# A change to a kernel

A Trainium2 kernel in raw Bass. Each change is traced through the code before it is run; then its result is given, and at the end why.

## The inputs

The reference program's inputs, by name, type and shape:

~~~text
x: float32 [50000, 256]
src: int32 [25000]
dst: int32 [25000]
edge_attr_256: float32 [25000, 256]
edge_attr_64: float32 [25000, 64]
L0_gnn_W1: float32 [256, 256]
L0_gnn_b1: float32 [256]
L0_gnn_gamma: float32 [256]
L0_gnn_beta: float32 [256]
L0_gnn_W2: float32 [256, 256]
L0_gnn_b2: float32 [256]
L0_gnn_eps: float32 [1]
L1_gnn_u: float32 [64, 128]
L1_gnn_W1: float32 [448, 512]
L1_gnn_b1: float32 [512]
L1_gnn_W2: float32 [512, 256]
L1_gnn_b2: float32 [256]
L2_gnn_W: float32 [256, 256]
L2_gnn_attn_l: float32 [8, 32]
L2_gnn_attn_r: float32 [8, 32]
L3_gnn_W: float32 [256, 256]
L3_gnn_att_src: float32 [4, 64]
L3_gnn_att_dst: float32 [4, 64]
L3_gnn_bias: float32 [256]
~~~

## The kernel

This version passes the check below. Parts that the changes do not touch are left out, as marked.

~~~python
import numpy as np
import concourse.bass as bass
from concourse import mybir
from contextlib import ExitStack
class Step:
    def __init__(self, s, b, n):
        self.s, self.b, self.n = s, b, n
    def plus(self, d):
        t = self.b + d
        return Step(self.s + d, t % 2, self.n + t // 2)
    def known(self):
        return isinstance(self.s, int)
# ... lines 13 to 23 left out
class Beat:
# ... lines 25 to 31 left out
    def slot(self, n):
        return self.i % n
    def turn(self, n):
        return self.m * (self.period // n) + self.i // n
# ... lines 36 to 46 left out
class Signal:
    def __init__(self, sem, base=0):
        self.sem, self.base = sem, base
    def after(self, n):
        return Signal(self.sem, self.base + n)
def wait(eng, signal, value):
    if isinstance(value, int) and value <= 0:
        return
    if isinstance(signal, Signal):
        eng.wait_ge(signal.sem, signal.base + value)
    else:
        eng.wait_ge(signal, value)
def gnn_program(nc, x, src, dst, ea256, ea64,
# ... lines 60 to 66 left out
    P = 128
    N, D = x.shape
    E, DE = ea64.shape
    HID = w1_1.shape[1]
    H2, H3 = al_2.shape[0], as_3.shape[0]
    FH = D // P
    KH = HID // P
    J = 4
# ... lines 75 to 91 left out
    TW = D + AW
# ... lines 93 to 103 left out
    WC = D + 2 * H3
    def node_view(t, k, cols=slice(None), start=0):
# ... lines 106 to 113 left out
    with ctx:
        def sb(name, shape, dt=F32):
            return ctx.enter_context(nc.sbuf_tensor(name, shape, dt))
        def sem(name):
            return ctx.enter_context(nc.semaphore(name))
# ... lines 119 to 188 left out
        psum = ctx.enter_context(nc.psum_tensor("psum", [P, 8, 512], F32))
# ... lines 190 to 256 left out
        def p1_sync(sp):
# ... lines 258 to 263 left out
            for i in range(0, NFILL, FILL):
                sp.dma_start(t0[i:i + FILL, :, :].rearrange("k p c -> p k c"),
                             zero[:, 0:3 * TW0].rearrange("p (a c) -> p a c", a=1).to_broadcast([P, FILL, 3 * TW0])).then_inc(s_c["fill0"], 16)
            sp.wait_ge(q["pad"], 7)
            sp.dma_start(fe_d.rearrange("(p c) a -> p (c a)", p=P), FE[:, :]).then_inc(s_c["fe"], 16)
        def p1_act_loads():
            loads = [(W1a[:, :, :], w1_0.rearrange("(f p) d -> p f d", p=P)),
# ... lines 271 to 278 left out
                     (b2a[:, :], b2_0.rearrange("(a d) -> a d", a=1).to_broadcast([P, D])),
                     (b2b[:, :], b2_1.rearrange("(a d) -> a d", a=1).to_broadcast([P, D])),
                     (bias3[:, :], bias_3.rearrange("(a d) -> a d", a=1).to_broadcast([P, D])),
                     (onepe[:, :], eps_0.rearrange("(a d) -> a d", a=1).to_broadcast([P, 1])),
# ... lines 283 to 288 left out
            for L, vs in ((2, (al_2, ar_2)), (3, (as_3, ad_3))):
                for i, v in enumerate(vs):
                    loads.append((att[L][:, i, :], v.rearrange("h d -> (h d)").rearrange("(a n) -> a n", a=1).to_broadcast([P, D])))
# ... lines 292 to 303 left out
        def p1_scalar(act):
            def load(k):
                b = k.slot(NX)
# ... lines 307 to 319 left out
            def body(k):
# ... lines 321 to 326 left out
                for j in range(J):
# ... lines 328 to 330 left out
                    act.activation(comb[:, k.slot(NC), j, :], psum[:, 2 + j, 0:TW0], ACT.Copy).then_inc(q["comb"], 1)
            for s in range(ES):
                body(beat(s, UNROLLED))
            for f in range(FH):
                act.wait_ge(q["wt"], f + 1)
                act.activation(Wg[3][:, f, 0:D], psum[:, 4 + f, 0:D], ACT.Copy, scale=0.5).then_inc(s_c["wg3"], 1)
# ... lines 337 to 339 left out
        def p1_gpsimd(pool):
# ... lines 341 to 384 left out
            done = first
            for s in range(ES):
                due = min(J * ES, first - (-(J * ES - first) * s // (ES - 9)))
                for i in range(done, due):
                    gather(i)
                done = due
                scatter(s)
            assert done == J * ES
            pool.wait_ge(q["scat"], 16 * J * ES)
        def p1_vector(v):
# ... lines 395 to 399 left out
            def first(k):
                wait(v, q["srow"], k.s - 1)
                wait(v, q["same"], J * (k.s - 1))
                v.tensor_scalar(srcF[:, k.slot(2), :], srcI[:, k.s, :], 0.0, None, ALU.add).then_inc(q["srcF"], 1)
            first(beat(0, UNROLLED))
            def body(k):
                b = k.slot(2)
# ... lines 407 to 416 left out
                for j in range(J):
                    v.wait_ge(q["same"], J * k.s + j + 1)
                    v.tensor_tensor_reduce(out=junk[j], in0=same[b][j], in1=psum[:, 6, (J - 1 - j) * P:J * P], scale=1.0, scalar=0.0,
# ... lines 420 to 426 left out
                v.wait_ge(e1_ea[k.slot(NX)], 32 * (k.turn(NX) + 1))
                for j in range(J):
                    v.tensor_tensor(out=msg[:, k.slot(NX), j, 0:D], in0=raw(k.s, j), in1=eat[:, k.slot(NX), j, :], op=ALU.mult).then_inc(q["msg"], 1)
# ... lines 430 to 447 left out
            starts = firF.rearrange("p (c h j) -> p c h j", h=1, j=J).to_broadcast([P, CS, H2, J])
# ... lines 449 to 483 left out
        def p1_tensor(pe):
            pe.wait_ge(s_c["id"], 8)
            def rows(k):
                pe.wait_ge(q["srcF"], k.s + 1)
                wait(pe, q["same"], J * (k.s - 1))
                b = k.slot(2)
                for j in range(J):
                    last = pe.matmul(psum[:, b, j * P:(j + 1) * P], srcF[:, b, j:j + 1].to_broadcast([P, P]), ident[:, :],
                                     start=True, stop=True)
                last.then_inc(q["srow"], 1)
            rows(beat(0, UNROLLED))
            def body(k):
                if live(k.plus(1), ES):
                    rows(k.plus(1))
                pe.wait_ge(q["msg"], J * (k.s + 1))
                for j in range(J):
                    wait(pe, q["comb"], J * (k.s - 1) + j + 1)
                    for i in range(j, J):
                        last = pe.matmul(psum[:, 2 + j, 0:TW0], same[k.slot(2)][i][:, j * P:(j + 1) * P], msg[:, k.slot(NX), i, :],
# ... lines 503 to 515 left out
            pe.matmul(psum[:, 7, 0:P], dF[:, C - 1:C].to_broadcast([P, P]), ident[:, :], start=True, stop=True).then_inc(q["row"], 1)
# ... lines 517 to 531 left out
        p2 = {k: sem(f"p2_{k}") for k in ("h", "tr", "hT", "mm", "h1", "st", "fin", "sq")}
# ... lines 533 to 537 left out
        def p2_sync(sp):
            r = p2
            def store(k):
                sp.wait_ge(r["h1"], FH * (k.s + 1))
                sp.dma_start(h1_d[k.s, :, :, :], h1[:, k.slot(4), :, :]).then_inc(n_w[k.slot(4)], 16)
            def body(k):
                b = k.slot(4)
# ... lines 545 to 547 left out
                a, n = node_view(tab0, k, slice(0, D))
# ... lines 549 to 559 left out
        def p2_vector(v):
            r = p2
            def h(k):
                b = k.slot(4)
                v.wait_ge(n_x[b], 16 * (k.turn(4) + 1))
                v.wait_ge(n_t[b], 16 * (k.turn(4) + 1))
                wait(v, r["tr"], k.s - 1)
                v.scalar_tensor_tensor(out=p2h[:, k.slot(2), :, :], in0=p2x[:, b, :, :], scalar=onepe[:, 0:1], in1=p2a[:, b, :, :],
# ... lines 568 to 570 left out
            def body(k):
                if live(k.plus(2), NS):
                    h(k.plus(2))
                for g in range(FH):
                    v.wait_ge(r["h1"], FH * k.s + g + 1)
                    a = h1[:, k.slot(4), g, :]
# ... lines 577 to 608 left out
        def p2_gpsimd(pool):
            pool.tensor_copy(blank[:, :, 0:D], bias3.rearrange("p (a d) -> p a d", a=1).to_broadcast([P, J, D])).then_inc(s_c["blank"], 1)
# ... lines 611 to 620 left out
        def p2_scalar(act):
            r = p2
            def evac(k):
                b = k.slot(2)
                act.wait_ge(r["tr"], k.s + 1)
                wait(act, r["mm"], FH * (k.s - 1))
                for f in range(FH):
                    act.activation(hT[:, b, f, :], psum[:, 2 * b + f, :], ACT.Copy).then_inc(r["hT"], 1)
            evac(beat(0, 4))
            def body(k):
                if live(k.plus(1), NS):
                    evac(k.plus(1))
                wait(act, n_w[k.slot(4)], 16 * k.turn(4))
                wait(act, r["st"], FH * (k.s - 3))
                for g in range(FH):
                    act.wait_ge(r["mm"], FH * k.s + g + 1)
                    act.activation(h1[:, k.slot(4), g, :], psum[:, 4 + 2 * k.slot(2) + g, :], ACT.Identity, bias=colv[:, 0, g:g + 1]).then_inc(r["h1"], 1)
            run_beats(act, NS, body, 4)
        def p2_tensor(pe):
            r = p2
            def tr(k):
                b = k.slot(2)
# ... lines 643 to 649 left out
            def body(k):
                b = k.slot(2)
# ... lines 652 to 655 left out
                for g in range(FH):
# ... lines 657 to 659 left out
                    last.then_inc(r["mm"], 1)
# ... lines 661 to 669 left out
        class Norm:
# ... lines 671 to 691 left out
            def scale(self, v, k, r, y):
# ... lines 693 to 735 left out
        def p3_loads(sp, k):
# ... lines 737 to 742 left out
            a, n = node_view(tab0, k, slice(D, TW0))
# ... lines 744 to 787 left out
        def p3_gpsimd(pool):
            def xb(k):
                pool.wait_ge(p3_x[k.b], 16 * (k.n + 1))
                pool.tensor_tensor(out=p3x[:, k.b, :, :], in0=p3x[:, k.b, :, :],
                                   in1=b2a[:, :].rearrange("p (a d) -> p a d", a=1).to_broadcast([P, J, D]), op=ALU.add).then_inc(p3["xb"], 1)
            def x1_b(k):
                pool.wait_ge(lnA.s["y"], J * (k.s + 1))
                wait(pool, lnB.s["y"], J * (k.s - 1))
                pool.tensor_tensor(out=x1b[:, k.b, :, :], in0=x1[:, k.b, :, :],
                                   in1=b2b[:, :].rearrange("p (a d) -> p a d", a=1).to_broadcast([P, J, D]), op=ALU.add).then_inc(p3["x1b"], 1)
# ... lines 798 to 840 left out
        def p3_scalar(act):
            def y(k):
                act.wait_ge(p3_h[k.b], 16 * (k.n + 1))
                wait(act, p3["mmA"], J * k.s)
                for f in range(FH):
                    act.activation(p3y[:, f, :], p3h[:, k.b, f, :], ACT.Relu, bias=bnB[:, f:f + 1], scale=bnA[:, f:f + 1]).then_inc(p3["y"], 1)
            def evac(k):
                for f in range(FH):
                    act.wait_ge(p3["tr"], (FH + 1) * k.s + f + 1)
                    act.activation(x1T[:, f, :], psum[:, BT, :], ACT.Copy).then_inc(p3["T"], 1)
                act.wait_ge(p3["tr"], (FH + 1) * (k.s + 1))
                act.activation(eT, psum[:, BT, :], ACT.Copy).then_inc(p3["T"], 1)
# ... lines 853 to 857 left out
            def lone_rows(k):
# ... lines 859 to 861 left out
                for j in range(J):
                    act.activation(x3d[:, k.b, j, :], x2[:, k.b, j, :], ACT.Identity, bias=zero[:, 0:1], scale=lonec[:, k.b, j:j + 1]).then_inc(lonely["lrow"], 1)
# ... lines 864 to 877 left out
        def p3_vector(v):
            def first(k):
# ... lines 880 to 885 left out
                v.tensor_tensor(out=em[:, k.b, :, :, :], in0=p3e[:, k.b, :, 0:DE].rearrange("p j (a d) -> p j a d", a=1).to_broadcast([P, J, 2, DE]),
                                in1=rc.rearrange("p (j a d) -> p j a d", a=1, d=1).to_broadcast([P, J, 2, DE]), op=ALU.mult).then_inc(p3["em"], 1)
# ... lines 888 to 896 left out
                lnA.scale(v, k, rA, x1[:, k.b, :, :])
# ... lines 898 to 1001 left out
        def heads(a, H):
            return a.rearrange("p (h a) -> p h a", a=1).to_broadcast([P, H, D // H])
# ... lines 1004 to 1007 left out
        def cols(h):
            return slice(1 + 2 * h, 3 + 2 * h)
        def pair(s, h):
            return slice(bank(s, 2 * h), bank(s, 2 * h) + 2)
        last, cur = slice(0, J), slice(1, J + 1)
# ... lines 1013 to 1016 left out
        SC3, MC3, WC3 = D, D + H3, WC
# ... lines 1018 to 1058 left out
        e2 = {k: Signal(sem(f"e2_{k}")) for k in
              ("tab", "rowd", "zero", "head", "hrow", "ev", "chain", "eL", "M", "d", "w", "s", "tail", "cf", "B", "A", "S", "xc",
               "mn", "ex", "u", "r", "nm", "end", "spread", "top", "wx", "wT", "old", "z", "wf", "new", "fix", "fixed")}
        e2.update(tr=Signal(p2["tr"], NS), mm=Signal(p2["mm"], FH * NS), st=Signal(lnA.s["st"], J * NS), mv=Signal(lnA.s["mv"], J * NS),
                  ve=Signal(lnA.s["ve"], NS), rs=Signal(lnA.s["rs"], NS), y=Signal(lnA.s["y"], J * NS))
        e2_gs = [Signal(e1_xg[b], 16 * J * sum(min(GRP, ES - GRP * h) for h in range(b, -(-ES // GRP), NGR))) for b in range(NG)]
        e2_gd = [Signal(n_x[b], 16 * USES[b]) for b in range(NG)]
        e2_xl = [Signal(n_t[b], 16 * USES[b]) for b in range(NG)]
        e2_rw = [Signal(n_w[b], 16 * USES[b]) for b in range(NG)]
        e2_sc = [Signal(s_xd[b], XD3[b]) for b in range(NG)]
# ... lines 1069 to 1146 left out
        def e2_tensor(pe):
            def tr(s, j):
# ... lines 1149 to 1153 left out
                for i, a in enumerate((xs2, xd2)):
                    for f in range(FH):
                        done = pe.transpose(psum[:, j % 2, (2 * i + f) * P:(2 * i + f + 1) * P], a[:, s % NG, j, f * P:(f + 1) * P], ident[:, :])
                done.then_inc(e2["tr"].sem, 1)
            def mm(s, j):
# ... lines 1159 to 1166 left out
                for f in range(FH):
                    done = pe.matmul(o[:, D + H2:D + 2 * H2], xT2[:, j % 2, 2 + f, :], Wg[2][:, f, D + H2:D + 2 * H2], start=(f == 0), stop=(f == FH - 1))
                done.then_inc(e2["mm"].sem, 1)
            pe.matmul(psum[:, 7, 0:P], dF[:, 0:1].to_broadcast([P, P]), ident[:, :], start=True, stop=True).then_inc(e2["rowd"].sem, 1)
            tr(0, 0)
            for s in range(CS):
                for j in range(J):
# ... lines 1174 to 1177 left out
                    mm(s, j)
            wait(pe, e2["end"], 2)
            for h in range(H2):
                done = pe.matmul(psum[:, h // 4, (h % 4) * P:(h % 4 + 1) * P], endrow2[:, MC2 + h:MC2 + h + 1].to_broadcast([P, P]), ident[:, :],
                                 start=True, stop=True)
            done.then_inc(e2["spread"].sem, 1)
            wait(pe, e2["wx"], 1)
            for h in range(H2):
                done = pe.transpose(psum[:, F0 + h // 4, (h % 4) * P:(h % 4 + 1) * P], zb2[:, h, :], ident[:, :])
            done.then_inc(e2["spread"].sem, 1)
# ... lines 1188 to 1190 left out
            for h in range(H2):
                done = pe.matmul(psum[:, F0 + 3, h:h + 1], wT2[:, h, :], endrow2[:, SC2 + h:SC2 + h + 1], start=True, stop=True)
            done.then_inc(e2["spread"].sem, 1)
        def e2_scalar(act):
            def ev(s, j):
                wait(act, e2["tr"], J * s + j + 1)
                wait(act, e2["mm"], J * s + j - 1)
                act.activation(xT2[:, j % 2, :, :], psum[:, j % 2, :].rearrange("p (i n) -> p i n", n=P), ACT.Copy).then_inc(e2["ev"].sem, 1)
# ... lines 1199 to 1202 left out
            def tail(s):
                wait(act, e2["s"], s + 1)
                wait(act, e2_rw[s % NG], 16 * (s // NG))
                act.activation(row2[:, s % NG, :, D:TW].rearrange("p j (t h) -> p t j h", t=2),
                               ms2[:, s % 2, :, :, 1:J + 1].rearrange("p t h j -> p t j h"), ACT.Copy).then_inc(e2["tail"].sem, 1)
            def relu_exp(n, rows, out, u):
                wait(act, e2["u"], u)
                act.activation(out, rows, ACT.Relu, scale=-1.0).then_inc(e2["mn"].sem, 1)
                wait(act, e2["mn"], n + 1)
                act.activation(out, out, ACT.Exp, scale=-1.0).then_inc(e2["ex"].sem, 1)
            def normed(s):
# ... lines 1214 to 1216 left out
                for j in range(J):
                    act.activation(y2[:, s % NG, j, :], rr2[:, s % 2, j, :], ACT.Identity, bias=nm2[:, s % 2, j:j + 1],
                                   scale=rs2[:, s % 2, j:j + 1]).then_inc(e2["y"].sem, 1)
# ... lines 1220 to 1237 left out
            act.activation(wT2, psum[:, F0:F0 + H2 // 4, :].rearrange("p a (h n) -> p (a h) n", n=P), ACT.Copy).then_inc(e2["wT"].sem, 1)
# ... lines 1239 to 1243 left out
        def e2_vector(v):
# ... lines 1245 to 1273 left out
            ends = lastF.rearrange("p (c h j) -> p c h j", h=1, j=J).to_broadcast([P, CS, H3, J])
# ... lines 1275 to 1286 left out
            def chain(s):
# ... lines 1288 to 1290 left out
                for h in range(2):
                    wait(v, e2["mm"], J * s + 2 * h + 2)
# ... lines 1293 to 1335 left out
            def sums_rows(s):
# ... lines 1337 to 1345 left out
                v.tensor_tensor(out=cf2, in0=ww2[:, 2 * b:2 * b + 2, :, cur],
                                in1=inv2.rearrange("p (a h) j -> p a h j", a=1).to_broadcast([P, 2, H2, J]), op=ALU.mult).then_inc(e2["cf"].sem, 1)
                wait(v, e2["cf"], 3 * s + 2)
                for h in range(2):
                    v.tensor_tensor(out=tB2[:, 2 * h:2 * h + 2, :].rearrange("p j (h c) -> p j h c", h=H2),
                                    in0=psum[:, pair(s, h), 0:D].rearrange("p j (h c) -> p j h c", h=H2),
                                    in1=cf2[:, 1, :, 2 * h:2 * h + 2].rearrange("p h (j a) -> p j h a", a=1).to_broadcast([P, 2, H2, D // H2]), op=ALU.mult).then_inc(e2["B"].sem, 1)
# ... lines 1353 to 1358 left out
                wait(v, e2["mm"], J * (s + 1))
# ... lines 1360 to 1370 left out
                    v.tensor_tensor(out=row2[:, c, j, 0:D], in0=row2[:, c, j, 0:D], in1=tB2[:, j, :], op=ALU.add).then_inc(e2["S"].sem, 1)
# ... lines 1372 to 1382 left out
            v.tensor_tensor(out=zb2, in0=psum[:, 0:H2 // 4, :].rearrange("p a (h n) -> p (a h) n", n=P),
                            in1=CT[2][:, :].rearrange("p (a n) -> p a n", a=1).to_broadcast([P, H2, P]), op=ALU.add).then_inc(e2["top"].sem, 1)
# ... lines 1385 to 1387 left out
            v.tensor_tensor(out=zb2, in0=zb2, in1=mx2.rearrange("p (h a) -> p h a", a=1).to_broadcast([P, H2, P]), op=ALU.subtract).then_inc(e2["top"].sem, 1)
# ... lines 1389 to 1404 left out
            v.tensor_tensor(out=wf2, in0=wf2, in1=sn2.rearrange("p (a h) -> p a h", a=1).to_broadcast([P, 2, H2]), op=ALU.mult).then_inc(e2["new"].sem, 1)
# ... lines 1406 to 1456 left out
        done2 = dict(zero=5, head=16, tr=J * CS, ev=J * CS, mm=J * CS, chain=CHAIN * CS, eL=3 * CS, M=2 * CS, d=2 * CS, w=CS, s=CS, tail=CS,
                     cf=3 * CS, B=2 * CS, A=J * CS, S=J * CS, end=2, spread=3, top=3, wx=1, wT=1, old=16, z=2, wf=1, new=13, fix=1, fixed=32)
        e3 = {k: e2[k].after(n) for k, n in done2.items()}
        e3.update({k: Signal(sem(f"e3_{k}")) for k in ("self", "ws", "om", "full")})
# ... lines 1461 to 1463 left out
        NXT, NTT = 8, 4
        l_x = [e2_rw[b].after(16 * turns(b)) for b in range(NG)] + [Signal(sem(f"l_x{b}")) for b in range(NXT - NG)]
# ... lines 1466 to 1508 left out
        def e3_tensor(pe):
            def tr(s, i):
# ... lines 1511 to 1515 left out
                for n, a in enumerate((xs3[:, s % NG, i, :], xd3[:, s % NG, J - 1 - i, :])):
                    for f in range(FH):
                        done = pe.transpose(psum[:, i % 2, (2 * n + f) * P:(2 * n + f + 1) * P], a[:, f * P:(f + 1) * P], ident[:, :])
                done.then_inc(e3["tr"].sem, 1)
            def mm(s, i):
# ... lines 1521 to 1526 left out
                for f in range(FH):
                    done = pe.matmul(o[:, D + H3:D + 3 * H3], xT3[:, i % 2, 2 + f, :], Wg[3][:, f, D + H3:D + 3 * H3], start=(f == 0), stop=(f == FH - 1))
                done.then_inc(e3["mm"].sem, 1)
            tr(0, 0)
            for s in range(CS):
                for i in range(J):
# ... lines 1533 to 1536 left out
                    mm(s, i)
            HD = D // H3
            wait(pe, e3["end"], 3)
            for h in range(H3):
                done = pe.matmul(psum[:, 0, h * P:(h + 1) * P], endrow3[:, MC3 + h:MC3 + h + 1].to_broadcast([P, P]), ident[:, :],
                                 start=True, stop=True)
            done.then_inc(e3["spread"].sem, 1)
            wait(pe, e3["wx"], 1)
            for h in range(H3):
                done = pe.transpose(psum[:, F0, h * P:(h + 1) * P], zb3[:, h, :], ident[:, :])
            done.then_inc(e3["spread"].sem, 1)
# ... lines 1548 to 1552 left out
            for h in range(H3):
                done = pe.matmul(psum[:, F0 + 2, D + h:D + h + 1], wT3[:, h, :], endrow3[:, WC3 + h:WC3 + h + 1], start=True, stop=True)
            done.then_inc(e3["spread"].sem, 1)
        def e3_scalar(act):
            def ev(s, i):
                wait(act, e3["tr"], J * s + i + 1)
                wait(act, e3["mm"], J * s + i - 1)
                act.activation(xT3[:, i % 2, :, :], psum[:, i % 2, :].rearrange("p (i n) -> p i n", n=P), ACT.Copy).then_inc(e3["ev"].sem, 1)
# ... lines 1561 to 1564 left out
            def tail(s):
                wait(act, e3["om"], s + 1)
                wait(act, e3_sc[s % NG], 16 * J * (s // NG))
                act.activation(fin3[:, s % NG, :, D:D + 3 * H3].rearrange("p j (t h) -> p t j h", t=3),
                               ms3[:, s % 2, :, :, 1:J + 1].rearrange("p t h j -> p t j h"), ACT.Copy).then_inc(e3["tail"].sem, 1)
# ... lines 1570 to 1582 left out
            act.activation(wT3, psum[:, F0, :].rearrange("p (h n) -> p h n", n=P), ACT.Copy).then_inc(e3["wT"].sem, 1)
            wait(act, e3["z"], 2)
            act.activation(wf3, df3, ACT.Exp).then_inc(e3["wf"].sem, 1)
        def e3_vector(v):
# ... lines 1587 to 1589 left out
            def chain(s):
                b, g = s % 2, CS - 1 - s
                tops = ms3[:, b, 1, :, :]
                for h in range(2):
                    wait(v, e3["mm"], J * s + 2 * h + 2)
# ... lines 1595 to 1630 left out
            def biased(s):
# ... lines 1632 to 1634 left out
                v.tensor_tensor(out=fin3[:, c, :, 0:D], in0=row3[:, s % 2, :, :], in1=bias3[:, :].rearrange("p (a d) -> p a d", a=1).to_broadcast([P, J, D]),
                                op=ALU.add).then_inc(e3["full"].sem, 1)
            def sums_rows(s):
                b = s % 2
                sums, omega = ms3[:, b, 0, :, :], ms3[:, b, 2, :, :]
                share = cf3[:, b, :, :, :]
# ... lines 1641 to 1648 left out
                v.tensor_tensor(out=share[:, :, :, cur], in0=ww3[:, b, 0:2, :, cur], in1=inv3.rearrange("p (a h) j -> p a h j", a=1).to_broadcast([P, 2, H3, J]),
# ... lines 1650 to 1652 left out
                for h in range(2):
                    v.tensor_tensor(out=tB3[:, 2 * h:2 * h + 2, :].rearrange("p j (h c) -> p j h c", h=H3),
                                    in0=psum[:, pair(s, h), 0:D].rearrange("p j (h c) -> p j h c", h=H3),
                                    in1=share[:, 1, :, 1 + 2 * h:3 + 2 * h].rearrange("p h (j a) -> p j h a", a=1).to_broadcast([P, 2, H3, D // H3]), op=ALU.mult).then_inc(e3["B"].sem, 1)
                    if h == 0:
                        v.tensor_tensor(out=share[:, 0, :, cur], in0=share[:, 0, :, cur], in1=sums[:, :, last], op=ALU.mult).then_inc(e3["cf"].sem, 1)
                wait(v, e3["cf"], 3 * s + 3)
                wait(v, e3["full"], s - 1)
                for j in range(J):
                    prev = row3[:, b, j - 1, :] if j else row3[:, 1 - b, J - 1, :]
                    wait(v, e3["S"], J * s + j)
                    v.tensor_tensor(out=split(row3[:, b, j, :], H3), in0=split(prev, H3), in1=heads(share[:, 0, :, 1 + j], H3), op=ALU.mult).then_inc(e3["A"].sem, 1)
                    if j == 0:
                        wait(v, e3["ws"], 2 * s + 2)
                        scan(v, omega, share[:, 0, :, :], om3[:, b, :, :], ALU.mult, ALU.add).then_inc(e3["om"].sem, 1)
                    wait(v, e3["A"], J * s + j + 1)
                    wait(v, e3["B"], 2 * s + j // 2 + 1)
                    v.tensor_tensor(out=row3[:, b, j, :], in0=row3[:, b, j, :], in1=tB3[:, j, :], op=ALU.add).then_inc(e3["S"].sem, 1)
            for s in range(CS):
                chain(s)
                if s > 0:
                    biased(s - 1)
                sums_rows(s)
            biased(CS - 1)
            lastrow = fin3[:, (CS - 1) % NG, J - 1, :]
            wait(v, e3["full"], CS)
            wait(v, e3["tail"], CS)
            v.tensor_copy(endrow3[:, D:TW], lastrow[:, D:TW]).then_inc(e3["end"].sem, 1)
            v.tensor_tensor(out=split(endrow3[:, 0:D], H3), in0=split(lastrow[:, 0:D], H3), in1=heads(lastrow[:, SC3:SC3 + H3], H3), op=ALU.mult).then_inc(e3["end"].sem, 1)
            wait(v, e3["end"], 2)
            v.tensor_tensor(out=endrow3[:, WC3:WC3 + H3], in0=lastrow[:, WC3:WC3 + H3], in1=lastrow[:, SC3:SC3 + H3], op=ALU.mult).then_inc(e3["end"].sem, 1)
            v.tensor_copy(newrow3, lastrow).then_inc(e3["new"].sem, 1)
            wait(v, e3["spread"], 1)
            v.tensor_tensor(out=zb3, in0=psum[:, 0, :].rearrange("p (h n) -> p h n", n=P),
                            in1=CT[3][:, :].rearrange("p (a n) -> p a n", a=1).to_broadcast([P, H3, P]), op=ALU.add).then_inc(e3["top"].sem, 1)
            wait(v, e3["top"], 1)
            v.tensor_reduce(mx3, zb3, AXX, ALU.max).then_inc(e3["top"].sem, 1)
            wait(v, e3["top"], 2)
            v.tensor_tensor(out=zb3, in0=zb3, in1=mx3.rearrange("p (h a) -> p h a", a=1).to_broadcast([P, H3, P]), op=ALU.subtract).then_inc(e3["top"].sem, 1)
            wait(v, e3["old"], 16)
            v.tensor_tensor(out=sn3, in0=mx3, in1=oldrow3[:, MC3:MC3 + H3], op=ALU.max).then_inc(e3["new"].sem, 1)
            wait(v, e3["new"], 2)
            v.tensor_tensor(out=df3[:, 0, :], in0=mx3, in1=sn3, op=ALU.subtract).then_inc(e3["z"].sem, 1)
            v.tensor_tensor(out=df3[:, 1, :], in0=oldrow3[:, MC3:MC3 + H3], in1=sn3, op=ALU.subtract).then_inc(e3["z"].sem, 1)
            wait(v, e3["wf"], 1)
            v.tensor_tensor(out=wf3[:, 1, :], in0=oldrow3[:, SC3:SC3 + H3], in1=wf3[:, 1, :], op=ALU.mult).then_inc(e3["new"].sem, 1)
            wait(v, e3["spread"], 3)
            wait(v, e3["z"], 2)
            v.tensor_tensor(out=sn3, in0=psum[:, F0 + 3, 0:H3], in1=wf3[:, 0, :], op=ALU.mult).then_inc(e3["new"].sem, 1)
            wait(v, e3["new"], 4)
            v.tensor_tensor(out=sn3, in0=sn3, in1=wf3[:, 1, :], op=ALU.add).then_inc(e3["new"].sem, 1)
            wait(v, e3["new"], 5)
            v.reciprocal(sn3, sn3).then_inc(e3["new"].sem, 1)
            wait(v, e3["new"], 6)
            v.tensor_tensor(out=wf3, in0=wf3, in1=sn3.rearrange("p (a h) -> p a h", a=1).to_broadcast([P, 2, H3]), op=ALU.mult).then_inc(e3["new"].sem, 1)
            wait(v, e3["new"], 7)
            v.tensor_tensor(out=split(newrow3[:, 0:D], H3), in0=split(psum[:, F0 + 2, 0:D], H3), in1=heads(wf3[:, 0, :], H3), op=ALU.mult).then_inc(e3["new"].sem, 1)
            v.tensor_tensor(out=newrow3[:, WC3:WC3 + H3], in0=psum[:, F0 + 2, D:D + H3], in1=wf3[:, 0, :], op=ALU.mult).then_inc(e3["new"].sem, 1)
            v.tensor_tensor(out=split(tO3[:, 0:D], H3), in0=split(oldrow3[:, 0:D], H3), in1=heads(wf3[:, 1, :], H3), op=ALU.mult).then_inc(e3["new"].sem, 1)
            v.tensor_tensor(out=tO3[:, WC3:WC3 + H3], in0=oldrow3[:, WC3:WC3 + H3], in1=wf3[:, 1, :], op=ALU.mult).then_inc(e3["new"].sem, 1)
            wait(v, e3["new"], 11)
            v.tensor_tensor(out=newrow3[:, 0:D], in0=newrow3[:, 0:D], in1=tO3[:, 0:D], op=ALU.add).then_inc(e3["new"].sem, 1)
            wait(v, e3["new"], 12)
            v.tensor_tensor(out=newrow3[:, WC3:WC3 + H3], in0=newrow3[:, WC3:WC3 + H3], in1=tO3[:, WC3:WC3 + H3], op=ALU.add).then_inc(e3["fix"].sem, 1)
        fresh()
        HD3 = D // H3
        PER = 8
        l_tt = take([NTT, J, TW])
        l_pr = take([2, J, D])
        l_sum = take([2, J, D])
        l_rr = take([4, J, D])
        l_y = take([4, J, D])
        l_xT = take([2, FH, STEP])
        l_st = take([J, 6])
        l_mv = take([J, 2])
        l_ve = take([J])
        l_neg = take([J])
        l_rs = take([2, J])
        l_nm = take([2, J])
        l_gap = take([1])
        l_tr = psum[:, 0:FH, :]
        l_un = psum[:, 6:8, :].rearrange("p a (j d) -> p (a j) d", j=2)
        cursor[0] = max(cursor[0], e3_end)
        l_xt = take([NXT, J, D])
# ... lines 1737 to 1743 stand in the diff
            b = k.slot(NXT)
            wait(sp, lp["r"], k.s - NXT + 1)
            a, n = node_view(x3_d, k)
            sp.dma_start(l_xt[0:n, b, :, :], a).then_inc(l_x[b].sem, 16)
        def l_sync(sp):
            def tables(k):
                b = k.slot(NTT)
                wait(sp, lp["t"], k.s - NTT + 1)
                a, n = node_view(tab, k)
                sp.dma_start(l_tt[0:n, b, :, :], a).then_inc(l_t[b].sem, 16)
            for s in range(NTT):
                tables(beat(s, PER))
            def body(k):
                if live(k.plus(NTT), NS):
                    tables(k.plus(NTT))
                if not (k.known() and k.s == 0) and live(k.plus(NXT - 1), NS):
                    l_rows(sp, k.plus(NXT - 1))
            run_beats(sp, NS, body, PER, tail=NXT)
            for b in range(4):
                wait(sp, l_w[b], 16 * ((NS + 3 - b) // 4))
        def l_tensor(pe):
            def tr(k):
                wait(pe, l_x[k.slot(NXT)], 16 * (k.turn(NXT) + 1))
                wait(pe, lp["xT"], FH * k.s)
                for f in range(FH):
                    for j in range(J):
                        done = pe.transpose(l_tr[:, f, j * P:(j + 1) * P], l_xt[:, k.slot(NXT), j, f * P:(f + 1) * P], ident[:, :])
                done.then_inc(lp["tr"].sem, 1)
            def mm(k):
                c = 2 + 2 * k.slot(2)
                wait(pe, lp["xT"], FH * (k.s + 1))
                wait(pe, lp["t"], k.s - 1)
                for j in range(J):
                    for f in range(FH):
                        done = pe.matmul(psum[:, c + j // 2, (j % 2) * D:(j % 2 + 1) * D], l_xT[:, k.slot(2), f, j * P:(j + 1) * P], Wg[3][:, f, 0:D],
                                         start=(f == 0), stop=(f == FH - 1))
                done.then_inc(lp["mm"].sem, 1)
            tr(beat(0, PER))
            def body(k):
                if live(k.plus(1), NS):
                    tr(k.plus(1))
                mm(k)
            run_beats(pe, NS, body, PER)
        def l_scalar(act):
            def evac(k):
                wait(act, lp["tr"], k.s + 1)
# ... lines 1790 to 1795 stand in the diff
                act.activation(l_un, l_sum[:, k.slot(2), :, :], ACT.Exp, bias=minus[:, 0:1]).then_inc(lp["ex"].sem, 1)
            def normed(k):
                b = k.slot(4)
                wait(act, lp["nm"], k.s + 1)
                wait(act, l_w[b], 16 * k.turn(4))
                for j in range(J):
                    act.activation(l_y[:, b, j, :], l_rr[:, b, j, :], ACT.Identity, bias=l_nm[:, k.slot(2), j:j + 1],
                                   scale=l_rs[:, k.slot(2), j:j + 1]).then_inc(lp["y"].sem, 1)
            def store(k):
                b = k.slot(4)
                wait(act, lp["y"], J * (k.s + 1))
                a, n = node_view(out, k)
                act.dma_start(a, l_y[0:n, b, :, :]).then_inc(l_w[b].sem, 16)
# ... lines 1809 to 1814 stand in the diff
                if not (k.known() and k.s < 3):
                    store(k.plus(-3))
                if not (k.known() and k.s < 2):
                    normed(k.plus(-2))
            run_beats(act, NS, body, PER, peel=PER)
            store(beat(NS - 3, PER))
            normed(beat(NS - 2, PER))
            store(beat(NS - 2, PER))
            normed(beat(NS - 1, PER))
            store(beat(NS - 1, PER))
        def l_gpsimd(pool):
            def residual(k):
                wait(pool, lp["u"], k.s + 1)
                wait(pool, lp["y"], J * (k.s - 3))
                pool.tensor_tensor(out=l_rr[:, k.slot(4), :, :], in0=l_pr[:, k.slot(2), :, :], in1=l_xt[:, k.slot(NXT), :, :], op=ALU.add).then_inc(lp["r"].sem, 1)
            def rstd(k):
                b = k.slot(2)
                wait(pool, lp["mv"], J * (k.s + 1))
                wait(pool, lp["nm"], k.s)
                pool.tensor_tensor(out=l_neg, in0=l_mv[:, :, 0], in1=minus[:, :], op=ALU.mult).then_inc(lp["ve"].sem, 1)
                pool.tensor_tensor(out=l_ve, in0=l_mv[:, :, 1], in1=lneps[:, 0:J], op=ALU.add).then_inc(lp["ve"].sem, 1)
                wait(pool, lp["y"], J * (k.s - 1))
                wait(pool, lp["ve"], 2 * k.s + 2)
                pool.tensor_tensor(out=l_rs[:, b, :], in0=l_ve, in1=expo[:, 0:J], op=ALU.pow).then_inc(lp["rs"].sem, 1)
                wait(pool, lp["rs"], k.s + 1)
                pool.tensor_tensor(out=l_nm[:, b, :], in0=l_neg, in1=l_rs[:, b, :], op=ALU.mult).then_inc(lp["nm"].sem, 1)
            def body(k):
                if not (k.known() and k.s < 1):
                    residual(k.plus(-1))
                if not (k.known() and k.s < 2):
                    rstd(k.plus(-2))
            run_beats(pool, NS, body, PER, peel=PER)
            residual(beat(NS - 1, PER))
            rstd(beat(NS - 2, PER))
            rstd(beat(NS - 1, PER))
        def l_vector(v):
# ... lines 1851 to 1862 stand in the diff
                wait(v, lp["ex"], k.s + 1)
                wait(v, lp["r"], k.s - 1)
                v.scalar_tensor_tensor(out=l_pr[:, k.slot(2), :, :], in0=l_un, scalar=1.0, in1=l_sum[:, k.slot(2), :, :], op0=ALU.min, op1=ALU.max).then_inc(lp["u"].sem, 1)
            def stats(k):
                wait(v, lp["r"], k.s + 1)
                wait(v, lp["mv"], J * k.s)
                for j in range(J):
                    v.bn_stats(l_st[:, j, :], l_rr[:, k.slot(4), j, :]).then_inc(lp["st"].sem, 1)
                wait(v, lp["st"], J * (k.s + 1))
                wait(v, lp["ve"], 2 * k.s)
                v.memset(l_gap, 0.0)
                for j in range(J):
                    v.bn_aggr(l_mv[:, j, :], l_st[:, j, :]).then_inc(lp["mv"].sem, 1)
            def body(k):
                weighted(k)
                if not (k.known() and k.s < 1):
                    unit(k.plus(-1))
                if not (k.known() and k.s < 2):
                    stats(k.plus(-2))
            run_beats(v, NS, body, PER, peel=PER)
            unit(beat(NS - 1, PER))
            stats(beat(NS - 2, PER))
            stats(beat(NS - 1, PER))
        PHASES.append((e2_sync, e2_scalar, e2_gpsimd, e2_vector, e2_tensor))
        PHASES.append((e3_sync, e3_scalar, e3_gpsimd, e3_vector, e3_tensor))
        PHASES.append((l_sync, l_scalar, l_gpsimd, l_vector, l_tensor))
        def everything(eng, which):
            for n, phase in enumerate(PHASES):
                phase[which](eng)
                barrier(eng, n + 1, which)
        @block.sync
        def _(sp):
            everything(sp, 0)
        @block.scalar
        def _(act):
            everything(act, 1)
        @block.gpsimd
        def _(pool):
            everything(pool, 2)
        @block.vector
        def _(v):
            everything(v, 3)
        @block.tensor
        def _(pe):
            everything(pe, 4)
_INS = ["x", "src", "dst", "edge_attr_256", "edge_attr_64",
        "L0_gnn_W1", "L0_gnn_b1", "L0_gnn_gamma", "L0_gnn_beta", "L0_gnn_W2", "L0_gnn_b2", "L0_gnn_eps",
        "L1_gnn_u", "L1_gnn_W1", "L1_gnn_b1", "L1_gnn_W2", "L1_gnn_b2",
        "L2_gnn_W", "L2_gnn_attn_l", "L2_gnn_attn_r",
        "L3_gnn_W", "L3_gnn_att_src", "L3_gnn_att_dst", "L3_gnn_bias"]
def kernel(**inputs):
    import numpy as np
    import concourse.bacc as bacc
    from concourse import mybir as mb
    from concourse.bass_utils import run_bass_kernel_spmd
    nc = bacc.Bacc("TRN2", target_bir_lowering=False, num_devices=1)
    arrays, args = {}, []
    for name in _INS:
        a = np.ascontiguousarray(inputs[name])
        arrays[f"in_{name}"] = a
        args.append(nc.dram_tensor(f"in_{name}", a.shape, mb.dt.from_np(a.dtype), kind="ExternalInput").ap())
    out = nc.dram_tensor("out_x", inputs["x"].shape, mb.dt.float32, kind="ExternalOutput").ap()
    gnn_program(nc, *args, out)
    r = run_bass_kernel_spmd(nc, [arrays], core_ids=[0])
    return r.results[0]["out_x"]
~~~

## The check

Each version is built for the chip and then run in the instruction-level simulator with its race detector on. The run must end, and the outputs must be finite and agree with the reference within bounds. A version can fail by a data race, a semaphore race, a deadlock, NaN or inf, wrong values, a read of memory that it has not written, or a refusal by the build. The simulator fills memory that was never written with NaN and refuses most reads of bytes that still belong to an earlier tile.

## Change 1, to the kernel above

~~~diff
--- before.py
+++ after.py
@@ -1737,7 +1737,7 @@
         lp = dict(tr=e3["tr"].after(J * CS), mm=e3["mm"].after(J * CS), xT=e3["ev"].after(J * CS), ex=e2["ex"].after(CS + 1),
                   u=e2["u"].after(CS), r=e2["r"].after(CS), st=e2["st"].after(J * CS), mv=e2["mv"].after(J * CS), ve=e2["ve"].after(2 * CS + 2),
                   rs=e2["rs"].after(CS + 1), nm=e2["nm"].after(CS + 1), y=e2["y"].after(J * CS))
-        lp.update({k: Signal(sem(f"l_{k}")) for k in ("pr", "t")})
+        lp.update({k: Signal(sem(f"l_{k}")) for k in ("pr", "t", "pa")})
         l_t = [e3_gd[b].after(16 * turns(b)) for b in range(NG)]
         l_w = [e2_xl[b].after(16 * turns(b)) for b in range(NG)]
         def l_rows(sp, k):
@@ -1790,6 +1790,14 @@
                 wait(act, lp["mm"], k.s - 1)
                 for f in range(FH):
                     act.activation(l_xT[:, k.slot(2), f, :], l_tr[:, f, :], ACT.Copy).then_inc(lp["xT"].sem, 1)
+            def share(k):
+                wait(act, lp["mm"], k.s + 1)
+                wait(act, l_t[k.slot(NTT)], 16 * (k.turn(NTT) + 1))
+                for h in range(H3):
+                    f = slice((J - 1) % 2 * D + h * HD3, (J - 1) % 2 * D + (h + 1) * HD3)
+                    done = act.activation(psum[:, 3 + 2 * k.slot(2), f], psum[:, 3 + 2 * k.slot(2), f], ACT.Copy,
+                                          scale=l_tt[:, k.slot(NTT), J - 1, WC3 + h:WC3 + h + 1])
+                done.then_inc(lp["pa"].sem, 1)
             def exps(k):
                 wait(act, lp["t"], k.s + 1)
                 wait(act, lp["u"], k.s)
@@ -1809,6 +1817,7 @@
             evac(beat(0, PER))
             evac(beat(1, PER))
             def body(k):
+                share(k)
                 if live(k.plus(2), NS):
                     evac(k.plus(2))
                 exps(k)
@@ -1851,12 +1860,14 @@
             def weighted(k):
                 b, c = k.slot(2), 2 + 2 * k.slot(2)
                 own = psum[:, c:c + 2, :]
+                mine = own.rearrange("p a (j h c) -> p (a j) h c", j=2, h=H3)[:, 0:J - 1, :, :]
                 wait(v, lp["mm"], k.s + 1)
                 wait(v, l_t[k.slot(NTT)], 16 * (k.turn(NTT) + 1))
-                v.tensor_tensor(out=own.rearrange("p a (j h c) -> p (a j) h c", j=2, h=H3), in0=own.rearrange("p a (j h c) -> p (a j) h c", j=2, h=H3),
-                                in1=l_tt[:, k.slot(NTT), :, WC3:WC3 + H3].rearrange("p j (h a) -> p j h a", a=1).to_broadcast([P, J, H3, HD3]),
+                v.tensor_tensor(out=mine, in0=mine,
+                                in1=l_tt[:, k.slot(NTT), 0:J - 1, WC3:WC3 + H3].rearrange("p j (h a) -> p j h a", a=1).to_broadcast([P, J - 1, H3, HD3]),
                                 op=ALU.mult).then_inc(lp["pr"].sem, 1)
                 wait(v, lp["pr"], k.s + 1)
+                wait(v, lp["pa"], k.s + 1)
                 v.tensor_tensor(out=l_sum[:, b, :, :], in0=own.rearrange("p a (j d) -> p (a j) d", j=2), in1=l_tt[:, k.slot(NTT), :, 0:D],
                                 op=ALU.add).then_inc(lp["t"].sem, 1)
             def unit(k):
~~~

### Trace

1. The hunks, in order.
- Hunk 1 adds the semaphore `lp["pa"]`, fresh, base 0.
- Hunk 2 adds `share(k)` on ScalarE: `H3` in-place activations on `psum[:, 3 + 2 * k.slot(2), f]`, scale taken from `l_tt[:, slot, J - 1, WC3 + h]`, one increment of `pa`.
- Hunk 3 calls `share(k)` first in the ScalarE body.
- Hunk 4 narrows the VectorE multiply in `weighted` to rows `0:J - 1` (`mine`) and adds `wait(v, lp["pa"], k.s + 1)` before the add into `l_sum`.

2. Geometry. `J = 4`, and `mm` writes `psum[:, c + j // 2, (j % 2) * D:(j % 2 + 1) * D]` with `c = 2 + 2 * k.slot(2)`. `own.rearrange("p a (j d) -> p (a j) d", j=2)` must match rows of width D in a 512-column bank, so D = 256.
- Even trips: c = 2; j = 0, 1 in bank 2, j = 2, 3 in bank 3. Odd trips: c = 4; banks 4 and 5.
- `share`: bank `3 + 2 * slot` is 3 or 5; `(J - 1) % 2 * D` = 256, so `f` runs over columns 256 to 511 by head. That is row j = 3.
- `mine` holds rows 0, 1, 2: all of bank c and columns 0 to 255 of bank c + 1, on 128 partitions.
Each row is scaled exactly once, and the bytes of the two engines are disjoint. Bank c + 1 is common to both.

3. Values and operands. Head h of row 3 is multiplied by `l_tt[:, slot, 3, WC3 + h]`, the column that the old broadcast gave it. A Copy with a `[128, 1]` SBUF scale is new; printed Copy lines carry no scale or the immediate `scale=0.5`. The Trainium skill, "ScalarE: Activation LUTs", states that scale may be a per-partition pointer operand, applied before the function. The output is fp32 in PSUM, a 4-byte write. `mine` has strides 256, HD3 and 1 inside one partition, and its multiply keeps a single PSUM input. Nothing printed makes these operands illegal.

4. Who writes what `share` reads? Row 3 is written by `mm(k)`, whose last matmul raises `lp["mm"]` to k + 1; `wait(act, lp["mm"], k.s + 1)` meets it. `l_tt` slot k mod 4 is written by `tables(k)`, and `wait(act, l_t[...], 16 * (k.turn(NTT) + 1))` asks for 16 at k = 0 to 3, 32 at k = 4 to 7. Both reads are ordered behind their writers by those two waits.

5. Can a later write overtake `share(k)`? `tables(k + 4)` refills the same slot after `wait(sp, lp["t"], k.s - NTT + 1)`, which for k + 4 is t ≥ k + 1. `mm(k + 2)` rewrites the banks after `wait(pe, lp["t"], k.s - 1)`, again t ≥ k + 1. `t` reaches k + 1 on the add of `weighted(k)`, which now stands behind `wait(v, lp["pa"], k.s + 1)`. That wait carries both reuses behind `share(k)`, provided `pa` covers all of its activations.

6. Does one increment cover `H3` activations? `done` is the last one. ScalarE's queue is strict FIFO, and the activations touch separate column ranges, so none reads another's result. The VectorE add reads all of them after an increment attached only to the last. Whether completion of the last implies completion of the earlier writes on ScalarE, the Trainium skill does not say. This remains a possible second finding. The counter itself is clean: one incrementing engine, one increment per trip, values 1, 2, up to NS, each awaited once.

7. Is there a cycle? Trip 0: `evac(0)` and `evac(1)` precede the loop, so xT reaches 2·FH = 4. PE runs `tr(0)`, `tr(1)` (needs xT ≥ 2), `mm(0)` (needs xT ≥ 2); mm = 1. `share(0)` passes, pa = 1, the add gives t = 1, `exps(0)` passes.
- Trip 1: `mm(1)` stands behind `tr(2)`, which needs xT ≥ 4, already given by `evac(1)`. `share(1)` gets mm = 2.
- Trip 5: `mm(5)` stands behind `tr(6)`, needing xT ≥ 12 from `evac(5)`, issued in body 3, and needs t ≥ 4 from `weighted(3)`, which needs only `share(3)`.
- Last trip: `share(NS - 1)` brings pa to NS, the value the last `weighted` awaits.
`exps(k - 1)` ahead of `share(k)` waits on t ≥ k and u ≥ k − 1, both from earlier VectorE bodies. Every wait points to an earlier trip or an earlier instruction of the same trip, so the run can end.

8. Can ScalarE and VectorE be in bank c + 1 together? At trip 0 `share(0)` is released by mm ≥ 1 and `l_t[0]` ≥ 16. The multiply of `weighted(0)` is released by the same two conditions: `wait(v, lp["mm"], k.s + 1)` and `wait(v, l_t[...], ...)`. ScalarE has finished its two `evac` calls or is finishing them, and `weighted(0)` is the first VectorE work of the phase.
- `share` holds no wait on `lp["pr"]`.
- `wait(v, lp["pa"], k.s + 1)` comes after the multiply, not before it.
So ScalarE reads and writes bank 3, columns 256 to 511, while VectorE reads and writes bank 3, columns 0 to 255, all four quadrants, with no semaphore path in either direction. Trip 1 repeats this in bank 5, and so does every trip to the last: the ScalarE waits ahead of `share(k)` reach VectorE only up to t ≥ k and u ≥ k − 1, which belong to earlier trips.

9. Do disjoint columns save it? The Trainium skill, "PSUM — Partial Sum Buffer", states that two different engines on one bank and quadrant at once raise `PSUM_COLLISION`, whether they touch the same bytes or disjoint columns, that colliding writes are mostly dropped, and that guarding must go by bank and quadrant, not by address. This kernel is raw Bass, so only the written semaphores separate engines. Before the change no printed ScalarE line of this phase touched banks 2 to 5: `evac` reads `l_tr` in banks 0 and 1, `exps` writes `l_un` in banks 6 and 7. The unordered pair is created by hunks 2 and 3 together.

10. Other neighbours of `share(k)`. PE may run `mm(k + 1)` in the other bank pair and `tr` in banks 0 and 1; `unit` reads banks 6 and 7. None shares bank c + 1. The add of `weighted(k - 2)` on the same banks precedes `mm(k)` through t ≥ k − 1. No wait was removed. One extra semaphore is small growth; the total cannot be formed from the printed lines.

11. Weighing. Values, reuse order and liveness hold. The unordered ScalarE and VectorE accesses to bank 3 exist on every schedule from trip 0 of the last phase, and rank first. The single increment of step 6 is only possible and would be of the same class. The remaining doubt is a detector that goes by bytes alone, under which the disjoint columns would let the version through. The forecast is a PSUM bank conflict in bank 3 between `share(0)` and the multiply of `weighted(0)`.

Verdict before the run: it fails with a data race (chance of passing: 22 in 100).

### Result

The version failed with a data race.

~~~text
PsumBankConflict: PSUM bank conflict (core 0): DVE READ(psum) and the earlier Activation WRITE(psum) both use PSUM bank 3, partitions 0-31, and nothing orders them: the earlier instruction is Activation instruction #2897 and engine DVE is only synchronized with Activation instructions through #2894.
Prior Instruction I-4901 : ACT Activation wait:S[rows_in0]>=832 out=[dt.float32@psum_set+1792:[[4096, 128], [1, 64]]] in=[dt.float32@psum_set+1792:[[4096, 128], [1, 64]], 0, dt.float32@arena_set+1080:[[32768, 128], [1, 1]], 0] func=ActivationFunctionType.Copy 
Current Instruction I-25622 : DVE TensorTensor wait:S[rows_in0]>=832 out=[dt.float32@psum_set+1024:[[4096, 128], [1, 768]]] in=[dt.float32@psum_set+1024:[[4096, 128], [1, 768]], dt.float32@arena_set+264:[[32768, 128], [272, 3], [1, 4], [0, 64]]] op=AluOpType.mult  update:S[l_pr]++1
~~~

## Trying a fix

Step 8 found it: ACT #2897, offset 1792, is head 0 of `share(0)` in bank 3; DVE I-25622, offset 1024 and 768 wide, is the `mine` multiply. `share` needs a wait on `lp["pr"]`; the add already waits on `pa`, so the multiply goes first.

~~~diff
--- before.py
+++ after.py
@@ -1794,4 +1794,5 @@
                 wait(act, lp["mm"], k.s + 1)
                 wait(act, l_t[k.slot(NTT)], 16 * (k.turn(NTT) + 1))
+                wait(act, lp["pr"], k.s + 1)
                 for h in range(H3):
                     f = slice((J - 1) % 2 * D + h * HD3, (J - 1) % 2 * D + (h + 1) * HD3)
~~~

`pr` reaches k + 1 when the multiply of `weighted(k)` completes, so `share(k)` follows it and `pa` holds the add behind `share(k)`. No cycle appears: the multiply needs ScalarE only through `exps(k - 2)` and older work. No count or space changes. What remains is the single `pa` increment over `H3` activations, which a stricter completion rule could refuse; the message's wording, synchronized through an instruction number, speaks against that. Chance of passing: 88 in 100.

The patched version passed the check.

The run confirms that one wait on `lp["pr"]` closes the bank conflict and that the detector accepts the single `pa` increment; no chip ran the patched version. The sentence on cycles is too narrow: the multiply of `weighted(k)` also stands behind the add of `weighted(k - 1)`, whose wait on `pa` needs `share(k - 1)`, which is newer than `exps(k - 2)`. That call still precedes `share(k)` on ScalarE, so no cycle follows. The wait cures the fault with more order than the banks need: `share(k)` now waits for rows 0 and 1 in bank c too, so its overlap with the multiply is given up. Splitting `mine` at row 2 could keep part of it.

## Why change 1 failed

The rule that decides the case comes from the message and from the Trainium skill, "PSUM — Partial Sum Buffer": two engines on one bank and quadrant must be ordered, whatever the columns. Before the change the multiply covered both banks, but VectorE did all the scaling itself. By that page a chip raises `PSUM_COLLISION` and mostly drops colliding writes when the accesses overlap.

The trace in hindsight. Step 8 decided it, by finding no wait between `share(k)` and the multiply in bank c + 1; step 9 supplied the bank rule. One clause of step 8 is too narrow: the ScalarE waits ahead of `share(k)` reach VectorE not only through t and u, since `normed(k - 3)` also waits on `lp["nm"]`, which stands behind `stats(k - 3)`. That too belongs to an earlier VectorE body, so the finding holds. The last sentence of step 7 is too wide: `evac(k + 2)` in ScalarE body k waits for `tr(k + 2)`, which TensorE issues in body k + 1. Besides the load of its rows, that transpose needs only `evac(k + 1)` and TensorE work up to `mm(k)`, all of which can finish without `evac(k + 2)`, so there is still no cycle.

The failing run settles the doubt of step 11: for two engines in PSUM the detector goes by bank and quadrant, not by bytes. The build accepted the pointer scale of step 3. The patched version keeps the single `pa` increment of step 6 and passed, so the simulator accepts it; the chip question stays open.

The numbers in the message fit "from trip 0" in step 11: `mm(0)` orders VectorE behind the two activations of `evac(0)`, up to #2894, those of `evac(1)` are #2895 and #2896, and #2897 is the first of `share(0)`. Step 7 takes `tr(0)` as ready once the left-out `barrier` and the load of its rows are behind it. Step 10 left the semaphore total unformed, and the build accepted it.

To carry over. When part of an in-place PSUM operation moves to a second engine, map each engine's accesses to banks and quadrants, and check that semaphores order the two engines wherever they share a bank and quadrant, even where the columns are disjoint.
